# A change to a kernel

A Trainium2 kernel in raw Bass. Each change is traced through the code before it is run; then its result is given, and at the end why.

## The inputs

From the reference program:

~~~python
kernel_name = 'mk_perceiver_d1_seqx_r2_e72c59'
~~~

The reference program's inputs, by name, type and shape:

~~~text
x: float32 [8, 64, 512]
ctx_1024: float32 [8, 1601, 512]
L0_xattn_Wq1: float32 [16, 512, 32]
L0_xattn_Wk1: float32 [16, 512, 32]
L0_xattn_Wv1: float32 [16, 512, 32]
L0_xattn_bv1: float32 [16, 32]
L0_xattn_Wq2: float32 [16, 512, 32]
L0_xattn_Wk2: float32 [16, 512, 32]
L0_xattn_Wv2: float32 [16, 512, 32]
L0_xattn_bv2: float32 [16, 32]
L0_xattn_g1: float32 [512]
L0_xattn_be1: float32 [512]
L0_xattn_g2: float32 [512]
L0_xattn_be2: float32 [512]
L0_xattn_g3: float32 [512]
L0_xattn_be3: float32 [512]
L0_xattn_Wf1: float32 [512, 2048]
L0_xattn_bf1: float32 [2048]
L0_xattn_Wf2: float32 [2048, 512]
L0_xattn_bf2: float32 [512]
L0_attn_Wq: float32 [512, 512]
L0_attn_Wk: float32 [512, 512]
L0_attn_Wv: float32 [512, 512]
L0_attn_conv_q: float32 [512, 4]
L0_attn_conv_k: float32 [512, 4]
L0_attn_conv_v: float32 [512, 4]
L0_attn_Wb: float32 [512, 4]
L0_attn_Wdec: float32 [512, 4]
L0_attn_Wmix: float32 [512, 4]
L0_attn_conv_mix: float32 [4, 4]
L0_attn_mix_bias: float32 [4]
L0_attn_rms_w: float32 [128]
L0_attn_Wo: float32 [512, 512]
L0_ffn_Wg: float32 [512, 8]
L0_ffn_bg: float32 [8]
L0_ffn_W1: float32 [8, 512, 2048]
L0_ffn_W2: float32 [8, 512, 2048]
L0_ffn_W3: float32 [8, 2048, 512]
~~~

## The kernel

This version passes the check below. Parts that the changes do not touch are left out, as marked.

~~~python
from contextlib import ExitStack
import numpy as np
import concourse.bass as bass
import concourse.mybir as mybir
F32 = mybir.dt.float32
F32R = mybir.dt.float32r
U32 = mybir.dt.uint32
ALU = mybir.AluOpType
ACT = mybir.ActivationFunctionType
AX = mybir.AxisListType
P = 128
B, S, D = 8, 64, 512
TOK = B * S
NT = TOK // P
NC = D // P
H, E = 16, 32
# ... lines 17 to 25 left out
GH = 4
NEXP = 8
CAP = int(TOK / NEXP * 1.25)
TAPS = 4
def build(nc, a, out):
    ctx = ExitStack()
    sems = {}
    def sem(name):
        if name not in sems:
            sems[name] = ctx.enter_context(nc.semaphore(name))
        return sems[name]
    base = 2176
    def at(name, offset, shape, dt=F32):
        return nc.alloc_sbuf_tensor_at(name, shape, dt, offset=base + offset)
# ... lines 40 to 43 left out
    bank = [sc[:, 0, :], sc[:, 1, :], sc[:, 2, :], sc[:, 3, :], ring[0][:, :], ring[1][:, :], turnbank[:, :], pv[:, :]]
    ident = at("ident", 0, [P, P])
# ... lines 46 to 49 left out
    mhalf = at("mhalf", 1248, [P, 64])
# ... lines 51 to 55 left out
    R = 12288
# ... lines 57 to 111 left out
    def over_tiles(v, n=NT):
        return v.unsqueeze(1).to_broadcast([v.shape[0], n, v.shape[1]])
    def over_width(v, w):
        return v.unsqueeze(2).to_broadcast([v.shape[0], v.shape[1], w])
# ... lines 116 to 120 left out
    def norm_rstd(pool, link, n, t):
        pool.wait_ge(sem("variance_ready"), norm_count(n, t))
        link(pool.tensor_scalar(rstd[:, t:t + 1], mv[:, t, 1:2], EPS, None, ALU.add))
        pool.tensor_tensor(rstd[:, t:t + 1], rstd[:, t:t + 1], mhalf[:, 0:1], ALU.pow).then_inc(sem("rstd_ready"), 1)
# ... lines 125 to 144 left out
    def pool_self(pool, link):
# ... lines 146 to 152 left out
        for i, half in enumerate((slice(0, S), slice(S, P))):
            pool.affine_select(out=mask[half, :, :], in_=mask[half, :, :], compare_op=ALU.is_ge, fill=MASKED, base=0,
                               pattern=[[0, NC], [-1, S]], channel_multiplier=1).then_inc(sem("mask_ready"), 1)
# ... lines 156 to 170 left out
    def dve_self(dve, link):
# ... lines 172 to 186 left out
        dve.tensor_tensor(wk_l[:, :, :], wk2[:, :, :], wk_h[:, :, :].bitcast(F32), ALU.subtract).then_inc(sem("split_low"), 1)
# ... lines 188 to 191 left out
        def shifted(t):
# ... lines 193 to 197 left out
            dve.tensor_tensor(s1[:, :].rearrange("p (i k) -> p i k", i=4), sc[:, :, 0:G],
                              over_tiles(mask[:, :, :].rearrange("p c k -> p (c k)"), 4), ALU.add).then_inc(sem("s1_masked"), 1)
            dve.wait_ge(sem("s1_masked"), t + 1)
            link(dve.tensor_reduce(nmax16, s1[:, :].rearrange("p (h k) -> p h k", h=H), AX.X, ALU.max, negate=True))
            dve.tensor_tensor(s1[:, :].rearrange("p (h k) -> p h k", h=H), s1[:, :].rearrange("p (h k) -> p h k", h=H),
                              over_width(nmax16, S), ALU.add).then_inc(sem("s1_ready"), 1)
        shifted(0)
        dve.wait_ge(sem("split_high"), 2)
        dve.tensor_tensor(wv_l[:, :, :], wv2[:, :, :], wv_h[:, :, :].bitcast(F32), ALU.subtract).then_inc(sem("split_low"), 1)
# ... lines 207 to 230 left out
    def act_self(act):
        for c in (2, 3):
            act.wait_ge(sem("turned"), 1)
            act.copy(nT[:, c, :], bank[c]).then_inc(sem("turned_copied"), 1)
# ... lines 235 to 238 left out
        act.copy(wk_h[:, :, :], wk2[:, :, :]).then_inc(sem("split_high"), 1)
        for c in (2, 3):
            act.wait_ge(sem("self_proj_done"), NC + c + 1)
            act.copy(kT1[:, c, :], bank[4 + c]).then_inc(sem("self_qk_copied"), 1)
# ... lines 243 to 248 left out
        act.copy(wv_h[:, :, :], wv2[:, :, :]).then_inc(sem("split_high"), 1)
# ... lines 250 to 255 left out
        for t in range(NT):
# ... lines 257 to 259 left out
            for q in (0, 1):
                act.copy(pT1[:, q * 512:(q + 1) * 512], bank[4 + q]).then_inc(sem("probs_copied"), 1)
# ... lines 262 to 264 left out
        for c in (2, 3):
            act.wait_ge(sem("turned"), 2)
            act.copy(nT[:, c, :], bank[c]).then_inc(sem("turned_copied"), 1)
# ... lines 268 to 271 left out
    def pe_self(pe):
# ... lines 273 to 279 left out
        for i, b0 in enumerate((0, 4)):
# ... lines 281 to 285 left out
        def scores(t):
            if t > 0:
                pe.wait_ge(sem("s1_masked"), t)
            for c in range(NC):
                for j in (0, 1):
                    for i in range(4):
                        rows, b = slice(E * i, E * i + E), 2 * t + j
# ... lines 293 to 308 left out
        def outputs(t):
# ... lines 310 to 314 left out
            for m_ in (0, 1):
                for i in range(4):
                    for j in (0, 1):
                        for q in (0, 1):
                            rows, u, h, k = slice(q * S, q * S + S), 2 * i + m_, 8 * m_ + 4 * q + i, 4 * m_ + i
# ... lines 320 to 438 left out
    def act_split(act, x):
# ... lines 440 to 443 left out
        act.copy(x_h[x % 2][:, :, 0:w], raw[x % 3][:, :, 0:w]).then_inc(sem("ctx_high"), 1)
# ... lines 445 to 463 left out
    def pe_project(pe, k):
# ... lines 465 to 476 left out
        else:
            i, half = job[3], job[4]
# ... lines 479 to 481 left out
            rows = tile_width(i)
# ... lines 483 to 487 left out
    def pe_scores(pe, n):
# ... lines 489 to 495 left out
        for j in (0, 1):
            w = W0 if j else WIDTHS[r]
            for i in range(4):
                rows = slice(E * i, E * i + E)
# ... lines 500 to 516 left out
    def pe_outputs(pe, n):
# ... lines 518 to 524 left out
        for j in (0, 1):
            count = len(tiles) - r * j
            for t in range(count):
                i = tile_index(r, j, t)
                rows = tile_width(i)
# ... lines 530 to 572 left out
    def job_views(k):
# ... lines 574 to 579 left out
        i, half = job[3], job[4]
        cols = slice(0, D) if half is None else slice(half * G, half * G + G)
        rows = tile_width(i)
        return v[b % 2][0:rows, i, cols], ring[k % 2][0:rows, 0:cols.stop - cols.start]
    def turned_views(n, k):
        rows = block_rows(n)
        return pT[0:rows, 4 * k:4 * k + 4, :].rearrange("p t w -> p (t w)"), turnbank[0:rows, :]
    def act_jobs(act, jobs):
        for k in jobs:
            if k % 2 == 0:
                act.wait_ge(sem("job_done"), k + 1)
                dst, src = job_views(k)
                act.copy(dst, src).then_inc(sem("job_copied_a"), 1)
            if k in LAST_JOB and JOBS[k][1] + 2 < NX:
                act_split(act, JOBS[k][1] + 2)
    def act_turned(act, n, k):
        if turn_owner(n, k) == "a":
            act.wait_ge(sem("tiles_turned"), turn_index(n, k) + 1)
            dst, src = turned_views(n, k)
            act.copy(dst, src).then_inc(sem("turned_a"), 1)
# ... lines 600 to 613 left out
    def act_part(act, g):
        act.wait_ge(sem("outputs_done"), B + 2 * g + 2)
        act.copy(part[:, g % 2, :], pv[:, 0:2 * P]).then_inc(sem("outputs_copied"), 1)
# ... lines 617 to 686 left out
    def dve_mix(dve, link, g):
# ... lines 688 to 697 left out
        dve.tensor_tensor(mixed, folded[:, 1, :, :], mixed, ALU.add).then_inc(sem("group_mixed"), 1)
# ... lines 699 to 701 left out
    def dve_join_shift(dve, link, b):
        own = nm[:, b % 2, 1, :]
        dve_swap(dve, link, jf[:, 2, :], own)
        link(dve.tensor_tensor(jf[:, 2, :], jf[:, 2, :], own, ALU.min))
        dve.tensor_tensor(jf[:, 1, :], jf[:, 2, :], own, ALU.subtract).then_inc(sem("join_shift"), 1)
# ... lines 707 to 717 left out
    def dve_join_add(dve, link, b):
# ... lines 719 to 722 left out
        dve.tensor_tensor(xa[r, t, :], xa[r, t, :], cat[r, :], ALU.add).then_inc(sem("cross_added"), 1)
    def dve_cross(dve, link):
        dve.wait_ge(sem("qT_ready"), NC)
        dve.memset(sc[S:P, :, FIRST[1] + W0:512], MASKED).then_inc(sem("pad_masked"), 1)
# ... lines 727 to 805 left out
    def copy_turned(eng, copy, n, chunks, dst):
        eng.wait_ge(sem("turned"), n + 1)
        for c in chunks:
            copy(dst[:, c, :], bank[c]).then_inc(sem("turned_copied"), 1)
# ... lines 810 to 829 left out
    def dve_ffn(dve, link):
        def split(k):
            full, hi, lo = split_views(*SPLITS[k])
            dve.wait_ge(sem("split_high"), 2 + (k + 1 if k < 2 else NC + k + 1))
            dve.tensor_tensor(lo, full, hi.bitcast(F32), ALU.subtract).then_inc(sem("split_low"), 1)
# ... lines 835 to 849 left out
        for t in range(NT):
            dve.wait_ge(sem("ffn_done"), t + 1)
            link(dve.tensor_tensor(tmp[:, t, :], bank[4 + t], xa[:, t, :], ALU.add))
# ... lines 853 to 855 left out
        for t in range(NT + 1):
            if t < NT:
                link(norm_shift(dve, 3, tmp, tmp, t, rows3[:, 1, :]))
                link(dve.tensor_tensor(xa[:, t, :], tmp[:, t, :], xres[:, t, :], ALU.add))
# ... lines 860 to 862 left out
    def act_ffn(act):
        act.wait_ge(sem("matrix0_loaded"), 32)
        act.wait_ge(sem("round_scored"), NR)
        for what, m in SPLITS:
            full, hi, lo = split_views(what, m)
            if what == "second" and m == 0:
                act.wait_ge(sem("turned"), 3)
                for c in range(NC):
                    act.copy(xb_h[:, c, :], bank[c]).then_inc(sem("split_high"), 1)
# ... lines 872 to 880 left out
            else:
                if m >= 2:
                    act.wait_ge(sem("hid_done" if what == "first" else "down_products"), m - 1)
                act.copy(hi, full).then_inc(sem("split_high"), 1)
    def pe_ffn(pe):
        pe_turn(pe, xa, 2)
        pe.wait_ge(sem("turned_copied"), 12)
        def hidden(m):
            pe.wait_ge(sem("split_low"), 2 + SPLITS.index(("first", m)) + 1)
            for c in range(NC):
                for n, (wt, xt) in enumerate(((w1_h, xb_h), (w1_h, xb_l), (w1_l, xb_h))):
# ... lines 892 to 894 left out
        def down(m):
            pe.wait_ge(sem("split_low"), 2 + SPLITS.index(("second", m)) + 1)
            pe.wait_ge(sem("split_low"), 2 + SPLITS.index(("hidden", m)) + 1)
            for t in range(NT):
                for n, (ht, wt) in enumerate(((hid_h, w2_h), (hid_h, w2_l), (hid_l, w2_h))):
# ... lines 900 to 910 left out
    NM = NT * GH
    LEVELS = (1, 2, 4, 8, 16, 32)
    kf = at("kf", R + 81920, [P, GH, TOK])
    qf = at("qf", R + 90112, [P, GH, TOK])
# ... lines 915 to 925 stand in the diff
    tbuf = at("tbuf", R + 176128, [P, NM, P])
    rbuf = at("rbuf", R + 184320, [P, NM, P])
    S0 = R + 192512
    conv = at("conv", S0, [P, 3, NC, TAPS])
    wgates = at("wgates", R + 210752, [P, NC, 64 + GH])
    egv = at("egv", R + 212800, [P, TOK])
    cmix = at("cmix", S0 + 384, [GH, TAPS])
    mbias = at("mbias", S0 + 416, [GH, 1])
    hbias = at("hbias", S0 + 448, [GH, 1])
    sel = at("sel", S0 + 512, [GH, GH, P])
    rmsw = at("rmsw", S0 + 2560, [P, 1])
    gtok = at("gtok", S0 + 3072, [P, 2, NT, GH])
    norms = at("norms", S0 + 3200, [P, 2, NM])
    scal = at("scal", S0 + 3328, [P, 4, NM])
    Z = at("Z", S0 + 3584, [P, 2, P])
    zint = at("zint", S0 + 4608, [P, 2, P], mybir.dt.int32)
    masks = at("masks", R + 155648, [P, len(LEVELS), P])
    mask1 = at("mask1", R + 158720, [P, P])
    incl = at("incl", R + 159232, [P, P])
    gamma = at("gamma", S0 + 5632, [GH, TOK])
    beta = at("beta", 2048, [GH, TOK])
    mixr = at("mixr", R + 122880, [GH, TOK])
    trow = at("trow", R + 124928, [GH, TOK])
    th = at("th", R + 131072, [P, 3 * NC, TOK])
    NPROJ = 3 * NC
    feats = (kf, qf, vf)
    squares = (th[:, 0:4, :], xT[:, :, :])
    gram_bank = (4, 5, 0, 1)
    turn_bank = (2, 3, 6, 7)
    def sp_delta(sp):
        sp.wait_ge(sem("normed"), 3 * NT)
        for i, name in enumerate(("dwk", "dwq", "dwv")):
            sp.dma_start(dw[i][:, :, :], w_dram(name)).then_inc(sem("dw_loaded"), 16)
        for i, name in enumerate(("conv_k", "conv_q", "conv_v")):
# ... lines 960 to 967 left out
    def pool_masks(pool, link):
# ... lines 969 to 972 left out
        link(pool.affine_select(out=Z[:, 0, :], in_=Z[:, 0, :], compare_op=ALU.is_gt, fill=0.0, base=0,
                                pattern=[[-1, P]], channel_multiplier=1))
        link(pool.affine_select(out=Z[:, 1, :], in_=Z[:, 1, :], compare_op=ALU.is_gt, fill=0.0, base=0,
                                pattern=[[1, P]], channel_multiplier=-1))
        def between(dst, z, lo, hi):
            link(pool.tensor_scalar(dst, z, float(lo), None, ALU.is_ge))
            link(pool.tensor_scalar(incl[:, :], z, float(hi), None, ALU.is_ge))
            link(pool.tensor_tensor(dst, dst, incl[:, :], ALU.subtract))
        for i, s in enumerate(LEVELS):
            between(masks[:, i, :], Z[:, 1, :], s, 2 * s)
        between(mask1[:, :], Z[:, 0, :], 1, 2)
        link(pool.tensor_scalar(incl[:, :], Z[:, 1, :], float(S), None, ALU.is_ge))
        link(pool.tensor_scalar(Z[:, 1, :], Z[:, 1, :], 1.0, None, ALU.is_ge))
        link(pool.tensor_tensor(incl[:, :], Z[:, 1, :], incl[:, :], ALU.subtract))
        link(pool.tensor_tensor(incl[:, :], incl[:, :], ident[:, :], ALU.add))
# ... lines 988 to 998 stand in the diff
        return v[:, 4 * t:4 * t + 4, :].rearrange("p m w -> p (m w)")
    def four3(v, t):
        return v[:, 4 * t:4 * t + 4, :]
    def bank3(i):
        return bank[i].rearrange("p (m w) -> p m w", m=4)
    def pool_delta(pool, link):
# ... lines 1005 to 1007 left out
        for i, f in enumerate((kf, qf)):
            pool.wait_ge(sem("feature_ready"), NC * (i + 1))
            if i == 1:
                pool.wait_ge(sem("proj_done"), NPROJ)
            pool.tensor_tensor(squares[i], f[:, :, :], f[:, :, :], ALU.mult).then_inc(sem("squares_ready"), 1)
        pool.wait_ge(sem("norms_summed"), 1)
# ... lines 1014 to 1030 stand in the diff
                .then_inc(sem("rms_ready"), 1)
    def dve_delta(dve, link):
        copy_turned(dve, dve.tensor_copy, 3, (0, 1), xT)
        dve.wait_ge(sem("delta_small_loaded"), 16 * 9)
        dve.tensor_scalar(hbias[:, :], mbias[:, :], 0.5, None, ALU.mult).then_inc(sem("hbias_ready"), 1)
        for i, g in enumerate((beta, gamma)):
            dve.wait_ge(sem("gate_tanh"), i + 1)
            dve.tensor_scalar(g[:, :], g[:, :], 0.5, 0.5, ALU.mult, ALU.add).then_inc(sem("gates_ready"), 1)
        logit = bank[4][0:GH, :].rearrange("p (b s) -> p b s", b=B)
# ... lines 1040 to 1042 left out
        for k in range(1, TAPS):
            ins = dve.scalar_tensor_tensor(mix3[:, :, k:S], logit[:, :, 0:S - k], cmix[:, TAPS - 1 - k:TAPS - k],
                                           mix3[:, :, k:S], ALU.mult, ALU.add)
            if k < TAPS - 1:
                link(ins)
        ins.then_inc(sem("mix_conv"), 1)
        dve.wait_ge(sem("mix_tanh"), 1)
        dve.scalar_tensor_tensor(mixr[:, :], trow[:, :], 1.0, mixr[:, :], ALU.add, ALU.mult).then_inc(sem("mix_silu"), 1)
        dve.wait_ge(sem("mix_tanh"), 2)
# ... lines 1052 to 1058 stand in the diff
        for n in range(NPROJ + 2):
            if n == 10:
                dve.wait_ge(sem("gates_turned"), 1)
                dve.tensor_copy(gtok[:, :, :, :].rearrange("p a t h -> p (a t h)"), bank[7][:, 0:2 * NM])\
                   .then_inc(sem("gtok_ready"), 1)
            if n == NPROJ:
                norms_out(0)
            if n < NPROJ:
# ... lines 1067 to 1069 left out
                for k in range(1, TAPS):
                    ins = dve.scalar_tensor_tensor(y3[:, :, k:S], x3[:, :, 0:S - k],
                                                   conv[:, n // NC, n % NC, TAPS - 1 - k:TAPS - k], y3[:, :, k:S],
                                                   ALU.mult, ALU.add)
                    if k < TAPS - 1:
                        link(ins)
                ins.then_inc(sem("conv_done"), 1)
            if 1 <= n <= NPROJ:
                m = n - 1
                dve.wait_ge(sem("tanh_first"), m + 1)
                ins = dve.scalar_tensor_tensor(dst(m), th[:, m, :], 1.0, dst(m), ALU.add, ALU.mult)
                ins.then_inc(sem("silu_first" if m < 2 * NC else "values_ready"), 1)
            if 2 <= n < 2 * NC + 2:
                m = n - 2
                dve.wait_ge(sem("tanh_second"), m + 1)
                dve.scalar_tensor_tensor(dst(m), th[:, m, :], 1.0, dst(m), ALU.add, ALU.mult)\
                   .then_inc(sem("feature_ready"), 1)
        dve.wait_ge(sem("gtok_ready"), 1)
        dve.wait_ge(sem("norms_ready"), 1)
        bt = gtok[:, 0, :, :].rearrange("p t h -> p (t h)")
        mt = gtok[:, 1, :, :].rearrange("p t h -> p (t h)")
        dve.tensor_tensor(scal[:, 0, :], scal[:, 0, :], bt, ALU.mult).then_inc(sem("factors_ready"), 1)
        dve.scalar_tensor_tensor(scal[:, 1, :], bt, 0.5, norms[:, 0, :], ALU.mult, ALU.mult).then_inc(sem("factors_ready"), 1)
        link(dve.tensor_scalar(scal[:, 2, :], mt, -1.0, 1.0, ALU.mult, ALU.add))
        link(dve.tensor_scalar(scal[:, 3, :], mt, 0.5, None, ALU.mult))
# ... lines 1095 to 1114 stand in the diff
            dve.wait_ge(sem("ema_ready") if h else sem("values_ready"), h or NC)
            link(dve.scalar_tensor_tensor(egv[:, :], four(tbuf, h), 1.0, vf[:, h, :], ALU.subtract, ALU.mult))
            link(dve.memset(tbuf[:, 4 * h:4 * h + 4, :].rearrange("p m w -> p (m w)")[:, 0:TOK:S], 0.0))
# ... lines 1118 to 1133 stand in the diff
        dve.wait_ge(sem("r1_ready"), NT)
        for t in range(NT):
            dve.wait_ge(sem("r2_done"), t + 1)
            dve.tensor_tensor(four(rbuf, t), four(rbuf, t), bank[t], ALU.subtract).then_inc(sem("u_ready"), 1)
        dve.wait_ge(sem("norms_ready"), 2)
        link(dve.tensor_tensor(scal[:, 2, :], scal[:, 2, :], norms[:, 1, :], ALU.mult))
        for t in range(NT):
            dve.wait_ge(sem("o_done"), t + 1)
            link(dve.tensor_tensor(four3(ybuf, t), bank3(4 + t), factor(2, t), ALU.mult))
            dve.wait_ge(sem("ema_turned"), t + 1)
            link(dve.tensor_tensor(four3(tbuf, t), bank3(t), factor(3, t), ALU.mult))
            link(dve.tensor_tensor(four(ybuf, t), four(ybuf, t), four(tbuf, t), ALU.add))
        for t in range(NT + 1):
            if t < NT:
                of_tile = norms[:, 0, 4 * t:4 * t + 4]
                link(dve.tensor_tensor(four(tbuf, t), four(ybuf, t), four(ybuf, t), ALU.mult))
                link(dve.tensor_reduce(of_tile, four3(tbuf, t), AX.X, ALU.add))
                dve.tensor_scalar(of_tile, of_tile, 1.0 / P, EPS, ALU.mult, ALU.add).then_inc(sem("mean_square"), 1)
            if t >= 1:
                dve.wait_ge(sem("rms_ready"), t)
                dve.tensor_tensor(four3(ybuf, t - 1), four3(ybuf, t - 1), over_width(norms[:, 0, 4 * t - 4:4 * t], P), ALU.mult)\
                   .then_inc(sem("mixed_ready"), 1)
        for c in (0, 1):
            dve.wait_ge(sem("turned"), 5)
            dve.tensor_scalar(kf[:, c, :], bank[c], rmsw[:, 0:1], None, ALU.mult).then_inc(sem("turned_copied"), 1)
        for t in range(NT):
            dve.wait_ge(sem("wo_done"), t + 1)
            link(dve.tensor_tensor(xa[:, t, :], xa[:, t, :], bank[4 + t], ALU.add))
            norm_stats(dve, link, xa, t)
            norm_apply(dve, 5, n2, xa, t).then_inc(sem("normed"), 1)
    def act_delta(act):
        copy_turned(act, act.copy, 3, (2, 3), xT)
        for i, g in enumerate((beta, gamma)):
            act.wait_ge(sem("gates_done"), 1)
            act.activation(g[:, :], bank[4][32 * (i + 1):32 * (i + 1) + GH, :], ACT.Tanh, scale=0.5).then_inc(sem("gate_tanh"), 1)
# ... lines 1169 to 1176 left out
        for n in range(NPROJ + 2):
# ... lines 1178 to 1181 left out
            if 1 <= n <= NPROJ:
                act.wait_ge(sem("conv_done"), n)
                act.activation(th[:, n - 1, :], src(n - 1), ACT.Tanh, scale=0.5).then_inc(sem("tanh_first"), 1)
            if 2 <= n < 2 * NC + 2:
                act.wait_ge(sem("silu_first"), n - 1)
                act.activation(th[:, n - 2, :], src(n - 2), ACT.Tanh, scale=0.25).then_inc(sem("tanh_second"), 1)
            if n in (9, 11):
# ... lines 1189 to 1206 stand in the diff
        for c in (2, 3):
            act.wait_ge(sem("turned"), 5)
            act.activation(kf[:, c, :], bank[c], ACT.Copy, scale=rmsw[:, 0:1]).then_inc(sem("turned_copied"), 1)
    def pe_delta(pe):
        pe_turn(pe, tmp, 3)
        pe.wait_ge(sem("turned_copied"), 16)
        pe.wait_ge(sem("delta_small_loaded"), 16 * 9)
        for c in range(NC):
            k = pe.matmul(bank[4][0:64 + GH, :], wgates[:, c, :], xT[:, c, :], start=c == 0, stop=c == NC - 1)
        k.then_inc(sem("gates_done"), 1)
# ... lines 1217 to 1223 stand in the diff
            if h >= 2:
                pe.wait_ge(sem("gamma_used_a"), h - 1)
            pe.matmul(bank[4 + h % 2], sel[:, h, :], gamma[:, :], start=True, stop=True).then_inc(sem("gamma_spread"), 1)
        pe.wait_ge(sem("dw_loaded"), 64)
        for n in range(NPROJ):
            if n >= 4:
                pe.wait_ge(sem("conv_done"), n - 3)
# ... lines 1231 to 1234 left out
            if n == 8:
                pe.wait_ge(sem("gates_ready"), 3)
                pe.wait_ge(sem("masks_ready"), 1)
                spread_gamma(0)
                spread_gamma(1)
                for i, g in enumerate((beta, mixr)):
                    for t in range(NT):
                        k = pe.transpose(bank[7][:, (i * NT + t) * GH:(i * NT + t + 1) * GH], g[:, t * P:(t + 1) * P],
                                         ident[0:GH, 0:GH])
                k.then_inc(sem("gates_turned"), 1)
            if n == 10:
                spread_gamma(2)
                spread_gamma(3)
# ... lines 1248 to 1268 stand in the diff
            if t == 2:
                pe.wait_ge(sem("norms_summed"), 1)
# ... lines 1271 to 1322 stand in the diff
            turn(t, t, lambda m: tile(ema, m), "ema_turned")
        for t in range(NT):
            pe.wait_ge(sem("mixed_ready"), t + 1)
            for c in range(NC):
                k = pe.transpose(bank[c][:, t * P:(t + 1) * P], ybuf[:, 4 * t + c, :], ident[:, :])
        k.then_inc(sem("turned"), 1)
        pe.wait_ge(sem("turned_copied"), 20)
        for t in range(NT):
            for c in range(NC):
                k = pe.matmul(bank[4 + t], kf[:, c, t * P:(t + 1) * P], dwo[:, c, :], start=c == 0, stop=c == NC - 1)
# ... lines 1333 to 1381 left out
    def sp_experts(sp):
        for n in range(NPALL):
# ... lines 1384 to 1386 left out
            elif n == NSLOT - 1:
                sp.wait_ge(sem("r1_done"), NT)
# ... lines 1389 to 1403 left out
        link(pool.affine_select(out=upper[:, :], in_=upper[:, :], compare_op=ALU.is_ge, fill=0.0, base=0,
                                pattern=[[1, P]], channel_multiplier=-1))
# ... lines 1406 to 1414 left out
    def dve_experts(dve, link):
        copy_turned(dve, dve.tensor_copy, 5, (0, 1), n2T)
        dve.wait_ge(sem("n2_high"), NT)
        dve.tensor_tensor(n2_l[:, :, :], n2[:, :, :], n2_h[:, :, :].bitcast(F32), ALU.subtract).then_inc(sem("n2_low"), 1)
# ... lines 1419 to 1426 left out
        dve.tensor_tensor(rw[:, 1, :], top[:, :, 1], top[:, :, 0], ALU.subtract).then_inc(sem("margin_ready"), 1)
        link(dve.tensor_copy(topf[:, :, :], topi[:, :, :]))
        link(dve.tensor_tensor(first[:, :, :], over_tiles(iotae[:, :]), over_width(topf[:, :, 0], NEXP), ALU.is_equal))
        link(dve.tensor_tensor(second[:, :, :], over_tiles(iotae[:, :]), over_width(topf[:, :, 1], NEXP), ALU.is_equal))
        dve.tensor_tensor(chosen[:, :, :], first[:, :, :], second[:, :, :], ALU.add).then_inc(sem("chosen_ready"), 1)
# ... lines 1432 to 1434 left out
        link(dve.tensor_scalar(pos[:, :, :], pos[:, :, :], -1.0, None, ALU.add))
        dve.tensor_tensor(slots[:, :, :], over_tiles(iotac[:, :], NT * NEXP),
                          over_width(pos[:, :, :].rearrange("p t e -> p (t e)"), CAP), ALU.is_equal).then_inc(sem("slots_ready"), 1)
        dve.wait_ge(sem("margin_exp"), 1)
        link(dve.tensor_scalar(rw[:, 0, :], rw[:, 1, :], 1.0, None, ALU.add))
        link(dve.reciprocal(rw[:, 0, :], rw[:, 0, :]))
        link(dve.tensor_tensor(rw[:, 1, :], rw[:, 1, :], rw[:, 0, :], ALU.mult))
        link(dve.tensor_tensor(first[:, :, :], first[:, :, :], over_width(rw[:, 0, :], NEXP), ALU.mult))
        link(dve.tensor_tensor(second[:, :, :], second[:, :, :], over_width(rw[:, 1, :], NEXP), ALU.mult))
        link(dve.tensor_tensor(weight[:, :, :], first[:, :, :], second[:, :, :], ALU.add))
# ... lines 1445 to 1447 left out
        dve.tensor_tensor(wpair[:, :, 1], flat, wpair[:, :, 0].bitcast(F32), ALU.subtract).then_inc(sem("weights_ready"), 1)
        dve_low(dve, 0)
        dve_low(dve, 1)
        for h in (0, 1):
            for c in range(NC):
                dve.wait_ge(sem("disp_high"), 4 * h + c + 1)
                s = slice(h * NEXP // 2 * CAP, (h + 1) * NEXP // 2 * CAP)
                dve.tensor_tensor(disp_l[:, c, s], bank[c + 4 - 4 * h][:, 0:NEXP // 2 * CAP], disp_h[:, c, s].bitcast(F32),
                                  ALU.subtract).then_inc(sem("disp_low"), 1)
            dve_low(dve, 2 + h)
        def turned_low(s):
            dve.wait_ge(sem("hT_high"), s + 1)
            f = slice(4 * (s % FB), 4 * (s % FB) + 4)
            dve.tensor_tensor(hT_l[:, f, :].rearrange("p f s -> p (f s)"), h_bank[:, 0:4 * CAP],
                              hT_h[:, f, :].rearrange("p f s -> p (f s)").bitcast(F32), ALU.subtract).then_inc(sem("hT_low"), 1)
        for e in range(NEXP):
            for fb in range(FB):
# ... lines 1465 to 1467 left out
                dve.scalar_tensor_tensor(eth[0:CAP, s % 2, :], eth[0:CAP, s % 2, :], 1.0, expand_bank(fb, 0)[0:CAP, :],
                                         ALU.add, ALU.mult).then_inc(sem("gated"), 1)
                dve_low(dve, i + 4)
                if e == 0 and fb < 2:
                    if fb == 0:
                        dve.wait_ge(sem("wslot_done"), 1)
                        dve.tensor_reduce(wslot[0:CAP, :], h_bank[0:CAP, 0:2 * NEXP].rearrange("p (e w) -> p e w", w=2), AX.X,
                                          ALU.add).then_inc(sem("wslot_ready"), 1)
# ... lines 1476 to 1484 left out
                dve_low(dve, i + 5)
            for q in range(FB - 1):
                dve_low(dve, splits_before(NPIECE * e + 2 * FB + q) + 4)
            dve.wait_ge(sem("eout_high"), e + 1)
            dve.scalar_tensor_tensor(eout_l[0:CAP, e, :], down_bank[0:CAP, :], wslot[0:CAP, e:e + 1],
                                     eout_h[0:CAP, e, :].bitcast(F32), ALU.mult, ALU.subtract).then_inc(sem("eout_low"), 1)
        for t in range(NT):
            dve.wait_ge(sem("y_done"), NT * (len(LEVELS) - 2) + t + 1)
            dve.tensor_tensor(xa[:, t, :], xa[:, t, :], y_bank[t], ALU.add).then_inc(sem("result_ready"), 1)
    def pe_experts(pe):
        pe_turn(pe, n2, 4)
        pe.wait_ge(sem("turned_copied"), 24)
        for t in range(NT):
            for c in range(NC):
                k = pe.matmul(bank[4][:, t * NEXP:(t + 1) * NEXP], n2T[:, c, t * P:(t + 1) * P], wg[:, c, :],
# ... lines 1500 to 1510 left out
        half = NEXP // 2
        for h in range(2):
            for c in range(NC):
                for t in range(NT):
                    for n, x in enumerate((n2_h, n2_l)):
                        k = pe.matmul(bank[c + 4 - 4 * h][:, 0:half * CAP], x[:, t, c * P:(c + 1) * P],
                                      slots[:, t * NEXP + h * half:t * NEXP + (h + 1) * half, :].rearrange("p e s -> p (e s)"),
# ... lines 1518 to 1522 left out
        def expand(s, up):
# ... lines 1524 to 1527 left out
            elif (fb, up) == (0, 1) and e > 0:
                pe.wait_ge(sem("hidden_ready"), s)
            elif (fb, up) == (1, 0) and e > 0:
                pe.wait_ge(sem("eout_low"), e)
            elif (fb, up) in ((2, 0), (3, 0)):
                pe.wait_ge(sem("hidden_ready"), s - 1)
            elif s > 0:
                pe.wait_ge(sem("gated"), s)
            piece_ready(n)
            out, tok, hi = expand_bank(fb, up), slice(e * CAP, (e + 1) * CAP), w_hi[splits_before(n) % 4]
            for c in range(NC):
                for i, (xt, wt) in enumerate(((disp_h, hi), (disp_h, w_lo[n % NSLOT]), (disp_l, hi))):
                    k = pe.matmul(out[0:CAP, :], xt[:, c, tok], wt[:, c, :], start=c == 0 and i == 0, stop=c == NC - 1 and i == 2)
            k.then_inc(sem("pieces_used"), 1)
        def turn_hidden(s):
# ... lines 1543 to 1545 left out
            elif s % FB == 0:
# ... lines 1547 to 1549 left out
            for f in range(4):
                k = pe.transpose(h_bank[:, f * CAP:(f + 1) * CAP], ehid[0:CAP, s % 2, f * P:(f + 1) * P], ident[0:CAP, 0:CAP])
# ... lines 1552 to 1574 left out
        def scatter(e):
# ... lines 1576 to 1579 left out
            for t in range(NT):
# ... lines 1581 to 1583 left out
                if e == NEXP - 1:
                    k.then_inc(sem("y_done"), 1)
# ... lines 1586 to 1615 left out
    def act_high(act, i):
        if i < len(SPLIT):
# ... lines 1618 to 1621 left out
            act.copy(w_hi[i % 4][:, :, :], w_raw[n % NSLOT][:, :, :]).then_inc(sem("split_high"), 1)
    def act_experts(act):
        for t in range(NT):
            act.wait_ge(sem("normed"), 4 * NT + t + 1)
            act.copy(n2_h[:, t, :], n2[:, t, :]).then_inc(sem("n2_high"), 1)
# ... lines 1627 to 1634 left out
        for h in (0, 1):
            for c in range(NC):
                act.wait_ge(sem("gathered"), 4 * h + c + 1)
                s = slice(h * NEXP // 2 * CAP, (h + 1) * NEXP // 2 * CAP)
                act.copy(disp_h[:, c, s], bank[c + 4 - 4 * h][:, 0:NEXP // 2 * CAP]).then_inc(sem("disp_high"), 1)
        def turned_high(s):
# ... lines 1641 to 1643 left out
            act.copy(dst.rearrange("p f s -> p (f s)"), h_bank[:, 0:4 * CAP]).then_inc(sem("hT_high"), 1)
        for e in range(NEXP):
            for fb in range(FB):
# ... lines 1647 to 1651 left out
                if e == 0 and fb < 2:
                    for x in (4 * fb, 4 * fb + 1):
                        act.wait_ge(sem("slots_turned"), x + 1)
                        act.copy(scat[0:CAP, x, :], y_bank[x % 4][0:CAP, :]).then_inc(sem("scat_ready_a"), 1)
# ... lines 1656 to 1679 left out
        link = Chain(pool, "pool_chain")
# ... lines 1681 to 1688 left out
        link = Chain(dve, "dve_chain")
# ... lines 1690 to 1742 left out
~~~

## The check

Each version is built for the chip and then run in the instruction-level simulator with its race detector on. The run must end, and the outputs must be finite and agree with the reference within bounds. A version can fail by a data race, a semaphore race, a deadlock, NaN or inf, wrong values, a read of memory that it has not written, or a refusal by the build. The simulator fills memory that was never written with NaN and refuses most reads of bytes that still belong to an earlier tile. The race detector takes semaphore waits and drains, with what follows from them, as order. Queue order serves between TensorE's matmuls and transposes, except in the row-tile case below; on another engine it does not order a compute instruction's write after an earlier compute instruction's read, whatever the distance. It also counts as data races, when nothing orders them, two engines on one PSUM bank and 32-partition quadrant, reads included; two matmuls from different row tiles of one tiling mode into one bank and quadrant; and two Pool instructions in which different Q7 cores both read or both write the same 16 partitions, the cores being counted from each operand's start partition. A wait on an engine's compute instruction covers its earlier compute instructions. Most reads of SBUF or PSUM bytes last written under another tensor's name are refused, padding included.

## Change 1, to the kernel above

~~~diff
--- before.py
+++ after.py
@@ -915,11 +915,15 @@
     vf = at("vf", R + 98304, [P, GH, TOK])
     ema = at("ema", R + 106496, [P, GH, TOK])
     vtok = at("vtok", R + 122880, [P, NM, P])
-    qk = at("qk", R + 131072, [P, NM, P])
-    nT_s = at("nT_s", R + 139264, [P, NM, P])
-    nT_all = at("nT_all", R + 147456, [P, NM, P])
-    xm = at("xm", R, [P, NM, P])
-    xmT = at("xmT", R + 8192, [P, NM, P])
+    qk = at("qk", R + 131072, [P, NM, S])
+    n_low = at("n_low", R + 135168, [P, NM, S])
+    nT_all = at("nT_all", R + 139264, [P, NM, S])
+    nT_s = [None] + [at(f"nT_s{l}", R + place, [P, NM, S]) for l, place in ((1, 143360), (2, 147456), (3, 151552), (4, 4096), (5, 12288))]
+    xm = at("xm", R, [P, NM, S])
+    xmT = at("xmT", R + 8192, [P, NM, S])
+    ylev = at("ylev", R + 167936, [P, NM, S])
+    own = at("own", R + 196096, [P, len(LEVELS) + 2, S])
+    incl_own = at("incl_own", R + 195328, [P, S])
     dwo = at("dwo", R + 159744, [P, NC, D])
     dw = [at(f"dw{i}", R + 167936 + 8192 * i, [P, NC, D]) for i in range(3)]
     ybuf = at("ybuf", R + 167936, [P, NM, P])
@@ -988,11 +992,27 @@
         link(pool.memset(sel[:, :, :], 0.0))
         pool.affine_select(out=sel[:, :, :], in_=sel[:, :, :], compare_op=ALU.not_equal, fill=1.0, base=0,
                            pattern=[[-1, GH], [0, P]], channel_multiplier=1).then_inc(sem("masks_ready"), 1)
+        pool.wait_ge(sem("masks_ready"), 1)
+        for i, half in enumerate((slice(0, S), slice(S, P))):
+            link(pool.tensor_copy(own[half, 0:len(LEVELS), :], masks[half, :, half]))
+            link(pool.tensor_copy(own[half, MASK1, :], mask1[half, half]))
+            link(pool.tensor_copy(incl_own[half, :], incl[half, half]))
+            pool.tensor_copy(own[half, IDENT, :], ident[half, half]).then_inc(sem("masks_ready"), 1)
+            pool.wait_ge(sem("masks_ready"), 2 + i)
     def dve_xor(dve, link):
         dve.wait_ge(sem("indices_ready"), 1)
         link(dve.tensor_tensor(zint[:, 0, :], zint[:, 0, :], zint[:, 1, :], ALU.bitwise_xor))
         link(dve.tensor_copy(Z[:, 0, :], zint[:, 0, :]))
         dve.tensor_copy(Z[:, 1, :], zint[:, 0, :]).then_inc(sem("xor_ready"), 1)
+    MASK1, IDENT = len(LEVELS), len(LEVELS) + 1
+    def eight(v, h):
+        return v[:, 8 * h:8 * h + 8, :]
+    def eight_bank(i):
+        return bank[i].rearrange("p (m w) -> p m w", m=8)
+    def each_own(i):
+        return over_tiles(own[:, i, :], 8)
+    def each_incl():
+        return over_tiles(incl_own[:, :], 8)
     def level_matrix(m):
         return slice((m % 4) * P, (m % 4 + 1) * P)
     def four(v, t):
@@ -1014,17 +1034,12 @@
         link(pool.tensor_tensor(norms[:, 0, :], norms[:, 0, :], mhalf[:, 0:NM], ALU.pow))
         pool.tensor_tensor(scal[:, 0, :], norms[:, 0, :], norms[:, 0, :], ALU.mult).then_inc(sem("norms_ready"), 1)
         for l in range(1, len(LEVELS)):
-            if l > 1:
-                pool.wait_ge(sem("y_done"), NT * (l - 1))
-            for t in range(NT):
+            for h in (0, 1):
                 if l == 1:
-                    pool.wait_ge(sem("nT_ready"), t + 1)
-                    pool.wait_ge(sem("xm_started"), 2 * t + 1)
-                pool.tensor_tensor(four3(nT_s, t), four3(nT_all, t), over_tiles(masks[:, l, :], 4), ALU.mult)\
-                    .then_inc(sem("level_ready"), 1)
-            if l == 1:
-                pool.wait_ge(sem("norms_summed"), 2)
-                pool.tensor_tensor(norms[:, 1, :], norms[:, 1, :], mhalf[:, 0:NM], ALU.pow).then_inc(sem("norms_ready"), 1)
+                    pool.wait_ge(sem("nT_ready"), h + 1)
+                pool.tensor_tensor(eight(nT_s[l], h), eight(nT_all, h), each_own(l), ALU.mult).then_inc(sem("level_ready"), 1)
+        pool.wait_ge(sem("norms_summed"), 2)
+        pool.tensor_tensor(norms[:, 1, :], norms[:, 1, :], mhalf[:, 0:NM], ALU.pow).then_inc(sem("norms_ready"), 1)
         for t in range(NT):
             pool.wait_ge(sem("mean_square"), t + 1)
             pool.tensor_tensor(norms[:, 0, 4 * t:4 * t + 4], norms[:, 0, 4 * t:4 * t + 4], mhalf[:, 0:4], ALU.pow)\
@@ -1052,7 +1067,7 @@
         dve.tensor_scalar(mixr[:, :], trow[:, :], 0.5, 0.5, ALU.mult, ALU.add).then_inc(sem("gates_ready"), 1)
         def norms_out(i):
             dve.wait_ge(sem("norms_done"), i + 1)
-            dve.tensor_scalar(norms[:, i, :], bank[6 - 2 * i][:, 0:NM], 16e-6, None, ALU.add)\
+            dve.tensor_scalar(norms[:, i, :], bank[(6, 2)[i]][:, 0:NM], 16e-6, None, ALU.add)\
                .then_inc(sem("norms_summed"), 1)
         def dst(n):
             return feats[n // NC][:, n % NC, :]
@@ -1095,20 +1110,22 @@
         dve.wait_ge(sem("factors_ready"), 2)
         def factor(i, t):
             return over_width(scal[:, i, 4 * t:4 * t + 4], P)
-        for t in range(NT):
-            dve.wait_ge(sem("gram_done"), t + 1)
-            dve.tensor_tensor(four3(nT_s, t), bank3(gram_bank[t]), factor(0, t), ALU.mult).then_inc(sem("n_ready"), 1)
-        dve.wait_ge(sem("masks_ready"), 1)
-        for t in range(NT):
-            dve.wait_ge(sem("n_ready"), t + 1)
-            link(dve.tensor_tensor(four3(xm, t), four3(nT_s, t), over_tiles(mask1[:, :], 4), ALU.mult))
-            dve.tensor_tensor(four3(xm, t), over_tiles(ident[:, :], 4), four3(xm, t), ALU.subtract).then_inc(sem("xm_started"), 1)
-            dve.wait_ge(sem("nT_ready"), t + 1)
-            link(dve.tensor_tensor(four3(xmT, t), four3(nT_all, t), over_tiles(masks[:, 0, :], 4), ALU.mult))
-            dve.tensor_tensor(four3(xmT, t), over_tiles(ident[:, :], 4), four3(xmT, t), ALU.subtract).then_inc(sem("xm_started"), 1)
-        for t in range(NT):
-            dve.wait_ge(sem("qk_done"), t + 1)
-            dve.tensor_tensor(four3(qk, t), bank3(turn_bank[t]), over_tiles(incl[:, :], 4), ALU.mult).then_inc(sem("qk_ready"), 1)
+        for h in (0, 1):
+            dve.wait_ge(sem("gram_done"), h + 1)
+            dve.tensor_tensor(eight(n_low, h), eight_bank(4 + h), over_width(scal[:, 0, 8 * h:8 * h + 8], S), ALU.mult)\
+               .then_inc(sem("n_ready"), 1)
+        dve.wait_ge(sem("masks_ready"), 3)
+        for h in (0, 1):
+            dve.wait_ge(sem("n_ready"), h + 1)
+            link(dve.tensor_tensor(eight(xm, h), eight(n_low, h), each_own(MASK1), ALU.mult))
+            dve.tensor_tensor(eight(xm, h), each_own(IDENT), eight(xm, h), ALU.subtract).then_inc(sem("xm_started"), 1)
+        for h in (0, 1):
+            dve.wait_ge(sem("nT_ready"), h + 1)
+            link(dve.tensor_tensor(eight(xmT, h), eight(nT_all, h), each_own(0), ALU.mult))
+            dve.tensor_tensor(eight(xmT, h), each_own(IDENT), eight(xmT, h), ALU.subtract).then_inc(sem("xmT_ready"), 1)
+        for h in (0, 1):
+            dve.wait_ge(sem("qk_done"), h + 1)
+            dve.tensor_tensor(eight(qk, h), eight_bank(4 + h), each_incl(), ALU.mult).then_inc(sem("qk_ready"), 1)
         norms_out(1)
         def running_average(h):
             dve.wait_ge(sem("gamma_used_a"), h + 1)
@@ -1118,16 +1135,16 @@
             dve.tensor_tensor_scan(ema[:, h, :], four(tbuf, h), egv[:, :], 0.0, ALU.mult, ALU.subtract)\
                .then_inc(sem("ema_ready"), 1)
         for l in range(1, len(LEVELS) - 1):
-            for t in range(NT):
-                n = NT * (l - 1) + t
+            for h in (0, 1):
+                n = 2 * (l - 1) + h
                 if l < len(LEVELS) - 2:
                     dve.wait_ge(sem("w_done"), n + 1)
-                    dve.tensor_tensor(four(xm, t), four(xm, t), bank[4 + t % 2], ALU.subtract).then_inc(sem("xm_ready"), 1)
+                    dve.tensor_tensor(eight(xm, h), eight(xm, h), eight_bank(4 + h), ALU.subtract).then_inc(sem("xm_ready"), 1)
                 dve.wait_ge(sem("wT_done"), n + 1)
-                dve.tensor_tensor(four(xmT, t), four(xmT, t), bank[6 + t % 2], ALU.subtract).then_inc(sem("xmT_ready"), 1)
+                dve.tensor_tensor(eight(xmT, h), eight(xmT, h), eight_bank(6 + h), ALU.subtract).then_inc(sem("xmT_ready"), 1)
             running_average(l - 1)
-            dve.wait_ge(sem("xm_ready"), NT * min(l, len(LEVELS) - 3))
-            dve.wait_ge(sem("xmT_ready"), NT * l)
+            dve.wait_ge(sem("xm_ready"), 2 * min(l, len(LEVELS) - 3))
+            dve.wait_ge(sem("xmT_ready"), 2 * l + 2)
         for t in range(NT):
             dve.wait_ge(sem("r1_done"), t + 1)
             dve.tensor_copy(four(rbuf, t), bank[t]).then_inc(sem("r1_ready"), 1)
@@ -1189,18 +1206,19 @@
                 for h in ((0, 1) if n == 9 else (2, 3)):
                     act.wait_ge(sem("gamma_spread"), h + 1)
                     act.copy(four(tbuf, h), bank[4 + h % 2]).then_inc(sem("gamma_used_a"), 1)
-        for t in range(NT):
-            act.wait_ge(sem("transposed_n"), t + 1)
-            act.copy(four(nT_all, t), bank[gram_bank[t]]).then_inc(sem("nT_ready"), 1)
+        for h in (0, 1):
+            act.wait_ge(sem("transposed_n"), h + 1)
+            act.copy(eight(nT_all, h), eight_bank(h)).then_inc(sem("nT_ready"), 1)
+        for t in range(NT):
             act.wait_ge(sem("v_turned"), t + 1)
             act.wait_ge(sem("factors_ready"), 2)
             for m in range(4 * t, 4 * t + 4):
                 ins = act.activation(vtok[:, m, :], bank[turn_bank[t]][:, level_matrix(m)], ACT.Copy, scale=scal[:, 1, m:m + 1])
             ins.then_inc(sem("vtok_ready"), 1)
         for l in range(1, len(LEVELS) - 1):
-            for t in range(NT):
-                act.wait_ge(sem("y_done"), NT * (l - 1) + t + 1)
-                act.copy(four(ybuf, t), bank[t]).then_inc(sem("y_ready"), 1)
+            for h in (0, 1):
+                act.wait_ge(sem("y_done"), 2 * (l - 1) + h + 1)
+                act.copy(eight(ylev, h), eight_bank(h)).then_inc(sem("y_ready"), 1)
         for t in range(NT):
             act.wait_ge(sem("c_done"), t + 1)
             act.copy(four(ybuf, t), bank[4 + t]).then_inc(sem("c_ready"), 1)
@@ -1217,7 +1235,7 @@
         def sum_squares(i):
             pe.wait_ge(sem("squares_ready"), i + 1)
             for m in range(NM):
-                k = pe.matmul(bank[6 - 2 * i][:, m:m + 1],
+                k = pe.matmul(bank[(6, 2)[i]][:, m:m + 1],
                               squares[i][:, m % GH, (m // GH) * P:(m // GH + 1) * P], ones[:, 0:1], start=True, stop=True)
             k.then_inc(sem("norms_done"), 1)
         def spread_gamma(h):
@@ -1248,21 +1266,35 @@
                 sum_squares(0)
         def tile(f, m):
             return f[:, m % GH, (m // GH) * P:(m // GH + 1) * P]
-        def each(b0, t, lhs, rhs, done):
+        def halves_of(f, m, j):
+            return f[:, m % GH, (m // GH) * P + j * S:(m // GH) * P + j * S + S]
+        def products(b0, h, lhs, rhs, done):
+            for m in range(8 * h, 8 * h + 8):
+                for j in (0, 1):
+                    k = pe.matmul(bank[b0][j * S:j * S + S, (m % 8) * S:(m % 8 + 1) * S], halves_of(lhs, m, j),
+                                  halves_of(rhs, m, j), start=True, stop=True)
+            k.then_inc(sem(done), 1)
+        def blocks(b0, h, lhs, rhs, done):
+            for m in range(8 * h, 8 * h + 8):
+                for j in (0, 1):
+                    rows = slice(j * S, j * S + S)
+                    k = pe.matmul(bank[b0][rows, (m % 8) * S:(m % 8 + 1) * S], lhs[rows, m, :], rhs(rows, m),
+                                  start=True, stop=True)
+            k.then_inc(sem(done), 1)
+        def wide(b0, t, lhs, rhs, done):
             for m in range(4 * t, 4 * t + 4):
-                k = pe.matmul(bank[b0][:, level_matrix(m)], lhs(m), rhs(m), start=True, stop=True)
+                for j in (0, 1):
+                    rows = slice(j * S, j * S + S)
+                    k = pe.matmul(bank[b0][rows, level_matrix(m)], lhs[rows, m, :], rhs[rows, m, :], start=True, stop=True)
             k.then_inc(sem(done), 1)
         def turn(b0, t, src, done):
             for m in range(4 * t, 4 * t + 4):
                 k = pe.transpose(bank[b0][:, level_matrix(m)], src(m), ident[:, :])
             k.then_inc(sem(done), 1)
         pe.wait_ge(sem("feature_ready"), NC)
-        for t in range(NT):
-            if t < 2:
-                pe.wait_ge(sem("gamma_used_a"), 3 + t)
-            else:
-                pe.wait_ge(sem("conv_done"), 7 + t)
-            each(gram_bank[t], t, lambda m: tile(kf, m), lambda m: tile(kf, m), "gram_done")
+        for h in (0, 1):
+            pe.wait_ge(sem("gamma_used_a"), 3 + h)
+            products(4 + h, h, kf, kf, "gram_done")
         pe.wait_ge(sem("values_ready"), NC)
         pe.wait_ge(sem("conv_done"), NPROJ)
         for t in range(NT):
@@ -1271,52 +1303,48 @@
             elif t == 3:
                 pe.wait_ge(sem("gtok_ready"), 1)
             turn(turn_bank[t], t, lambda m: tile(vf, m), "v_turned")
-        for t in range(NT):
-            pe.wait_ge(sem("n_ready"), t + 1)
-            turn(gram_bank[t], t, lambda m: nT_s[:, m, :], "transposed_n")
+        for h in (0, 1):
+            pe.wait_ge(sem("n_ready"), h + 1)
+            blocks(h, h, n_low, lambda rows, m: ident[rows, rows], "transposed_n")
         pe.wait_ge(sem("feature_ready"), 2 * NC)
-        for t in range(NT):
-            pe.wait_ge(sem("vtok_ready"), t + 1)
-            each(turn_bank[t], t, lambda m: tile(kf, m), lambda m: tile(qf, m), "qk_done")
-        pe.wait_ge(sem("nT_ready"), NT)
+        for h in (0, 1):
+            products(4 + h, h, kf, qf, "qk_done")
+        pe.wait_ge(sem("vtok_ready"), 1)
         sum_squares(1)
+        pe.wait_ge(sem("nT_ready"), 2)
         for l in range(1, len(LEVELS) - 1):
-            for t in range(NT):
+            for h in (0, 1):
                 if l == 1:
-                    pe.wait_ge(sem("xm_started"), 2 * t + 2)
-                    if t >= 2:
-                        pe.wait_ge(sem("qk_ready"), t - 1)
-                pe.wait_ge(sem("level_ready"), NT * (l - 1) + t + 1)
-                if l > 1:
-                    pe.wait_ge(sem("xm_ready"), NT * (l - 2) + t + 1)
-                each(t, t, lambda m: nT_s[:, m, :], lambda m: xm[:, m, :], "y_done")
-            for t in range(NT):
-                pe.wait_ge(sem("y_ready"), NT * (l - 1) + t + 1)
-                n = NT * (l - 1) + t
-                if n >= 2:
-                    pe.wait_ge(sem("xmT_ready"), n - 1)
-                elif n == 0:
-                    pe.wait_ge(sem("norms_summed"), 2)
-                if n < 2:
-                    pe.wait_ge(sem("qk_ready"), 3 + n)
+                    pe.wait_ge(sem("xm_started"), h + 1)
+                else:
+                    pe.wait_ge(sem("xm_ready"), 2 * (l - 2) + h + 1)
+                pe.wait_ge(sem("level_ready"), 2 * (l - 1) + h + 1)
+                blocks(h, h, nT_s[l], lambda rows, m: xm[rows, m, :], "y_done")
+            for h in (0, 1):
+                if l == 1:
+                    pe.wait_ge(sem("xmT_ready"), h + 1)
+                    pe.wait_ge(sem("qk_ready"), h + 1)
+                    pe.wait_ge(sem("vtok_ready"), NT)
+                else:
+                    pe.wait_ge(sem("xmT_ready"), 2 * (l - 1) + h + 1)
+                pe.wait_ge(sem("y_ready"), 2 * (l - 1) + h + 1)
                 if l < len(LEVELS) - 2:
-                    each(4 + t % 2, t, lambda m: xmT[:, m, :], lambda m: ybuf[:, m, :], "w_done")
-                each(6 + t % 2, t, lambda m: ybuf[:, m, :], lambda m: xmT[:, m, :], "wT_done")
-        for t in range(NT):
-            pe.wait_ge(sem("xmT_ready"), NT * (len(LEVELS) - 3) + t + 1)
-            each(t, t, lambda m: xmT[:, m, :], lambda m: vtok[:, m, :], "r1_done")
+                    blocks(4 + h, h, xmT, lambda rows, m: ylev[rows, m, :], "w_done")
+                blocks(6 + h, h, ylev, lambda rows, m: xmT[rows, m, :], "wT_done")
+        pe.wait_ge(sem("norms_summed"), 2)
+        for t in range(NT):
+            pe.wait_ge(sem("xmT_ready"), 2 * (len(LEVELS) - 2) + t // 2 + 1)
+            wide(t, t, xmT, vtok, "r1_done")
+        pe.wait_ge(sem("level_ready"), 2 * (len(LEVELS) - 1))
         for t in range(NT):
             pe.wait_ge(sem("r1_ready"), t + 1)
-            pe.wait_ge(sem("level_ready"), NT * (len(LEVELS) - 2) + t + 1)
-            if t == 0:
-                pe.wait_ge(sem("xmT_ready"), NT * (len(LEVELS) - 2))
-            each(4 + t, t, lambda m: nT_s[:, m, :], lambda m: rbuf[:, m, :], "c_done")
+            wide(4 + t, t, nT_s[len(LEVELS) - 1], rbuf, "c_done")
         for t in range(NT):
             pe.wait_ge(sem("c_ready"), t + 1)
-            each(t, t, lambda m: xmT[:, m, :], lambda m: ybuf[:, m, :], "r2_done")
+            wide(t, t, xmT, ybuf, "r2_done")
         for t in range(NT):
             pe.wait_ge(sem("u_ready"), t + 1)
-            each(4 + t, t, lambda m: qk[:, m, :], lambda m: rbuf[:, m, :], "o_done")
+            wide(4 + t, t, qk, rbuf, "o_done")
         for t in range(NT):
             if t == 0:
                 pe.wait_ge(sem("ema_ready"), GH)
~~~

### Trace

1. Hunks in the diff's order.
 - Allocations: `qk`, `n_low`, `nT_all`, `nT_s[1..5]`, `xm`, `xmT`, `ylev` become [P,16,64], 4096 bytes each; `own` and `incl_own` are new.
 - `pool_masks`: copies diagonal blocks of the masks, two more `masks_ready`. New helpers `eight`, `eight_bank`, `each_own`, `each_incl`.
 - `pool_delta`: five levels by two halves, 10 `level_ready`.
 - `norms_out`: bank 2 for i=1.
 - `dve_delta`: halves instead of four tiles; `xmT_ready` now also counts the two initial writes.
 - `act_delta`: `nT_all` and `ylev` by halves; 2 `y_ready` per level.
 - `pe_delta`: `products`, `blocks`, `wide` replace `each`; 2 each of `y_done`, `w_done`, `wT_done` per level.

2. Do the new places overlap live bytes? `own` at R+196096 is S0+3584, 2048 bytes, exactly `Z` and `zint`. Pool waits `masks_ready` 1, behind its last `Z` read; DVE's reads of `zint` lie before `xor_ready`. `incl_own` is S0+2816 to 3072, between `rmsw` and `gtok`. Whether an unseen tensor of an earlier phase lies there is in lines left out. Within the printed names it is free.

3. Pool half copies: half 1 starts at partition 64, so core 0 works on bytes that core 4 wrote. The wait on `masks_ready` 1 orders that, `link` chains the copies, and `pool.wait_ge(sem("masks_ready"), 2 + i)` ends each half. DVE waits 3. PE's wait for 1 still covers `sel`. All increments are Pool's, in order.

4. `th` is R+131072 to 155648, two KiB per index. `n_low` lies on th[2..3], under `squares[0]`. Pool's squares go through PE `norms_done` 1 and DVE `norms_out(0)` before DVE writes `n_low`. `nT_all` (th[4..5]) is written by ACT after `transposed_n`, hence after `n_ready`, hence after every DVE `th` read. `nT_s[1..3]` on th[6..11] follow `nT_ready`. `nT_s[4]` (R+4096) and `nT_s[5]` (R+12288) sit in the spans that the old `xm` and `xmT` took. No printed reader of another name remains there. Each name is fully written, both halves, before PE reads it.

5. Banks up to the levels. Gram h goes to bank 4+h after `gamma_used_a` 3+h, the ACT read of `spread_gamma(2)` and `(3)`. DVE reads it, `n_ready` h+1. `blocks(h, h, n_low, ...)` goes to banks 0 and 1 after `conv_done` 12. The `qk` products reuse banks 4 and 5 after `n_ready` 2. `sum_squares(1)` takes bank 2 after `vtok_ready` 1, which is ACT's read of turn_bank[0]. No two engines meet on a bank.

6. Row tiles: in `blocks`, j=0 uses rows 0-63 and writes partitions 0-63; j=1 uses 64-127 and writes 64-127. Different quadrants of a bank, so the row-tile conflict does not arise. `products` contracts all 128 rows with outputs at 0 or 64. Each matmul has `start=True` and accumulates nothing, so clearing bits over a bank harms no sum, as the Trainium skill's PSUM page says that bits are cleared and data kept. Column use is 8×64 = 512 fp32, one bank; `wide` uses 4×128, also 512. Start partitions and fp32 dtypes are legal.

7. Level loop, l=1, h=0: `xm_started` 1, `level_ready` 1, y into bank 0, `y_done` 1. ACT copies to `ylev`, `y_ready` 1. PE waits `xmT_ready` 1, `qk_ready` 1, `vtok_ready` 4, then writes banks 4 and 6. DVE subtracts: `xm_ready` 1, `xmT_ready` 3. l=2, h=1: PE wants `xm_ready` 2 before y and `xmT_ready` 4 before w; DVE's l=1, h=1 gives 2 and 4. l=4, h=1: `level_ready` 8, `xm_ready` 6, then `xmT_ready` 8; three levels give `xm_ready` 6, and DVE ends with `xmT_ready` 10. DVE's own waits `2 * min(l, 3)` and `2 * l + 2` match.

8. Could ACT overwrite `ylev` while PE reads it for level l-1? ACT waits `y_done` 2(l-1)+h+1, an instruction later in PE's queue than those reads; the wait covers them. ACT's `ybuf` write over `ylev` waits `c_done`, later still, and `ybuf` is wholly rewritten before r2.

9. Tail: r1 waits `xmT_ready` 9, 9, 10, 10 and `norms_summed` 2 (bank 2 read). c waits `r1_ready` and `level_ready` 10; Pool gives 5×2 = 10. r2 and o reuse banks behind `r1_ready` and `c_ready`. The arithmetic keeps its form, since the full masks were block diagonal for S=64.

10. Do all consumers of the changed counts follow? `y_done` used to reach 4 levels × 4 = 16 here. It now reaches 4 × 2 = 8: `blocks` increments once per call, on its last matmul. The same semaphore is used later in `dve_experts`, which the diff does not touch: `dve.wait_ge(sem("y_done"), NT * (len(LEVELS) - 2) + t + 1)`. With NT=4 and six levels that is 17, 18, 19, 20.

11. What else raises `y_done`? In `scatter`, `if e == NEXP - 1: k.then_inc(sem("y_done"), 1)` inside `for t in range(NT)`: four. The old total was 16+4 = 20, exactly the last wait. The new total is 8+4 = 12. No other printed line increments it. DVE stops at 17 for ever, before the first `result_ready`.

12. Other stale counts: `sp.wait_ge(sem("r1_done"), NT)` still gets four from `wide`. `norms_ready` 2, `u_ready`, `c_ready` and `ema_turned` keep their counts. `level_ready` and `xmT_ready` have no other printed waiter.

13. Weighing: the delta phase itself traces clean, with no race, stale read or illegal operand found in the printed lines. The expert tail waits for a count of 17 on a semaphore that ends at 12, on every schedule. The forecast is a hang in the final residual add on DVE, with the output never written.

Verdict before the run: it deadlocks (chance of passing: 3 in 100).

### Result

The version deadlocked.

~~~text
DeadlockException: Deadlock detected!
simulate(): machine quiescent with 5 timeline(s) still parked — deadlock:
  Core 0: DVE is stuck at I-3554 (TensorTensor, kernel.py:1521): y_done (Sem237) is 12 and must be >= 17. Everything found on this core that adds to it has run; PE I-17072 (Matmult, kernel.py:1610) is the last in program order.
  Core 0: SP is stuck at I-540 (DMACopy, kernel.py:1704): result_ready (Sem130) is 0 and must be >= 1. DVE I-3554 (TensorTensor, kernel.py:1521) would add 1, but DVE is stuck at it; 3 more instructions would add to it.
~~~

## Trying a fix

Steps 10 and 11 found it. The message's `y_done` of 12 is their 8 from `blocks` plus 4 from `scatter`, and its 17 is DVE's wait for t = 0. SP's `result_ready` at 0 only follows. The wait's base must become two per level, giving 9 to 12.

~~~diff
--- before.py
+++ after.py
@@ -1518,5 +1518,5 @@
                                      eout_h[0:CAP, e, :].bitcast(F32), ALU.mult, ALU.subtract).then_inc(sem("eout_low"), 1)
         for t in range(NT):
-            dve.wait_ge(sem("y_done"), NT * (len(LEVELS) - 2) + t + 1)
+            dve.wait_ge(sem("y_done"), 2 * (len(LEVELS) - 2) + t + 1)
             dve.tensor_tensor(xa[:, t, :], xa[:, t, :], y_bank[t], ALU.add).then_inc(sem("result_ready"), 1)
     def pe_experts(pe):
~~~

With base 8, the waits 9 to 12 match the four increments of the last expert's `scatter`, one per tile in PE's order, so every `xa` add follows its own bank's last product. The last wait equals the total, and no allocation changes. The first run reached the final add without another report. What remains is a wrong value that only the comparison with the reference would show, or a race reported at the end. Chance of passing: 90 in 100.

The patched version passed the check.

The run confirms the repaired threshold: the waits 9 to 12 end and the outputs agree with the reference. It was not run on a chip. The patch cures the fault, adds no more order than needed, and gives up no overlap and no part of the change. The printed code shows no other place to mend. The forecast's "its own bank's last product" rests on left-out lines of `scatter` and on the left-out `y_bank`, so it was only likely.

## Why change 1 failed

A wait for a later phase's increments, on a semaphore that an earlier phase also raises, must have as its base what the earlier phase now raises; this is plain arithmetic from the code. Before the change, four `each` calls per level with `"y_done"` matched the factor `NT`. A chip would hang as well (not run): the Trainium skill's "Debugging Trainium Hangs" names unsatisfiable semaphore waits as a cause of hangs.

The trace in hindsight. The forecast of a hang was right, and steps 10 and 11 decided it. Three side remarks are too broad, and none touches the verdict. Step 1 counts 2 `w_done` per level, but `if l < len(LEVELS) - 2` gives none at l=4. Step 4 says that each name is written in both halves before PE reads it, but waits such as `pe.wait_ge(sem("n_ready"), h + 1)` cover only the half about to be read, which is all that is needed. Step 8 says that `ybuf` is wholly rewritten before r2, but `pe.wait_ge(sem("c_ready"), t + 1)` covers only the tiles up to t, which again is enough.

Step 2 left open whether an unseen tensor lies under `incl_own`, and step 4 spoke only of printed readers because the place of `xT` and other tensors is left out. The patched version keeps all these placements and the level loop, so the simulator accepts them; it settles nothing about them on a chip.

To carry over. When a loop is regrouped so that it raises a semaphore a different number of times, search the whole kernel for every wait on that name, later phases included, and recompute each threshold from the increments that now come up to and including the one it must see. Too high a threshold can hang, and too low a one can let the wait end early.
